# A change to a kernel

A Trainium2 kernel in Tile for eight cores. Each change is traced through the code before it is run; then its result is given, and at the end why.

## The inputs

From the reference program:

~~~python
kernel_name = 'mk_conv_preact_d2_conv_nchw256_4bc721'
~~~

The reference program's inputs, by name, type and shape, before any split over the cores:

~~~text
x: bfloat16 [8, 256, 64, 64]
L0_conv_w_qkv: bfloat16 [768, 256, 1, 1]
L0_conv_w_dw: bfloat16 [768, 1, 5, 5]
L0_conv_w_pw: bfloat16 [768, 8, 1, 1]
L0_conv_w_proj: bfloat16 [256, 512, 1, 1]
L1_conv_weight: bfloat16 [256, 256, 3, 3]
L1_conv_bias: bfloat16 [256]
~~~

## The kernel

This version passes the check below.

~~~python
import numpy as np
import ml_dtypes
import concourse.bass as bass
from concourse import mybir
from concourse.libnrt import PhysicalAddress
from concourse.replica_groups import get_dma_mask_from_physical, logical_to_physical_core_id
BF = mybir.dt.bfloat16
F16 = mybir.dt.float16
F32 = mybir.dt.float32
ALU = mybir.AluOpType
ACTF = mybir.ActivationFunctionType
E = mybir.EngineType
GN_EPS = 1e-5
ATT_EPS = 1e-15
POOLY = (2, 5)
def input_shard_spec():
    return {"x": (("core_a", "core_b", "hbm"), None, None, None)}
def _constants():
    p = np.arange(128)
    parts = []
    offs = {}
    def put(name, a):
        full = np.zeros((128, a.shape[1]), np.float32)
        full[: a.shape[0]] = a
        offs[name] = (sum(q.shape[1] for q in parts), a.shape[1])
        parts.append(full)
    put("ident", np.eye(128))
    gA = (p // 64) * 8 + p % 8
    put("mask1", (gA[:, None] == gA[None, :]).astype(np.float32))
    put("mask2", ((p[:, None] // 32 == p[None, :] // 32) & (p[:, None] % 4 == p[None, :] % 4)).astype(np.float32))
    put("sel2", (p[:, None] // 4 == np.arange(32)[None, :]).astype(np.float32))
    c64 = np.arange(64)
    put("selA", (c64[None, :] % 16 == gA[:, None]).astype(np.float32))
    put("selB", (c64[None, :] % 16 == p[:, None] // 8).astype(np.float32))
    for kind, g in enumerate((gA, p // 8)):
        for par in range(2):
            put(f"bc{kind}{par}", (p[:, None] % 32 == 16 * par + g[None, :]).astype(np.float32))
    q = np.arange(64)
    e = [((q[:, None] == q[None, :] // 8) & (q[None, :] % 8 == d)).astype(np.float32) for d in range(8)]
    s = [(q[:, None] == 8 * o + q[None, :] // 8).astype(np.float32) for o in range(8)]
    c2 = np.concatenate(e + s, 1).astype(ml_dtypes.bfloat16)
    cb = np.concatenate(parts, 1).astype(ml_dtypes.bfloat16)
    g8 = (p[:, None] // 8 == p[None, :] // 8).astype(np.float32) / 8
    s2 = (p[:, None] // 4 == np.arange(32)[None, :]).astype(np.float32)
    cf = np.concatenate([g8, s2], 1).astype(np.float32)
    return cb, offs, cf, c2
def kernel(tc, ins, outs):
    nc = tc.nc
    x, out = ins["x"], outs[0]
    wq_d, wd_d, wp_d = ins["L0_conv_w_qkv"], ins["L0_conv_w_dw"], ins["L0_conv_w_pw"]
    wj_d, w3_d, b3_d = ins["L0_conv_w_proj"], ins["L1_conv_weight"], ins["L1_conv_bias"]
    cb, offs, cf, c2 = _constants()
    cb_d = nc.inline_tensor(cb, name="cbf16")
    cf_d = nc.inline_tensor(cf, name="cf32")
    c2_d = nc.inline_tensor(c2, name="c2bf16")
    I32 = mybir.dt.int32
    alt = [0]
    def evac(o, i, relu=False, eng=None):
        if eng is None:
            alt[0] += 1
            eng = "v" if alt[0] % 2 else "s"
        if eng == "v":
            if relu:
                nc.vector.tensor_scalar(o, i, 0.0, None, ALU.max)
            else:
                nc.vector.tensor_copy(o, i)
        else:
            nc.scalar.activation(o, i, ACTF.Relu if relu else ACTF.Copy)
    keep = tc.sbuf_pool(name="keep", bufs=1)
    with keep as kp:
        CB = kp.tile([128, cb.shape[1]], BF, name="CB")
        CF = kp.tile([128, cf.shape[1]], F32, name="CF")
        xt = kp.tile([128, 2, 64, 64], BF, name="xt")
        W3 = kp.tile([128, 2, 9, 256], F16, name="W3")
        bias = kp.tile([128, 2], F32, name="bias")
        b16 = kp.tile([128, 2], BF, name="b16")
        WX = kp.tile([128, 4, 256], BF, name="WX")
        WPA = kp.tile([128, 2, 256], BF, name="WPA")
        WPB = kp.tile([128, 8, 256], BF, name="WPB")
        DEN = kp.tile([128, 4, 2, 32], BF, name="DEN")
        epsA = kp.tile([128, 1], F32, name="epsA")
        st1 = kp.tile([128, 2, 5, 6], F32, name="st1")
        sa1 = kp.tile([128, 2, 2], F32, name="sa1")
        mv1 = kp.tile([128, 2, 2], F32, name="mv1")
        st2 = kp.tile([128, 2, 2, 8], F32, name="st2")
        def C(name):
            o, w = offs[name]
            return CB[:, o:o + w]
        def xload(eng, kt, hf):
            eng.dma_start(out=xt[:, kt, hf * 16:(hf + 1) * 16, :], in_=x[0, kt * 128:(kt + 1) * 128, hf * 16:(hf + 1) * 16, :])
        xload(nc.scalar, 0, 3)
        xload(nc.sync, 0, 0)
        xload(nc.scalar, 0, 2)
        for kt, hf in ((0, 1), (1, 0), (1, 3), (1, 2), (1, 1)):
            xload(nc.sync, kt, hf)
        nc.vector.memset(epsA[:], ATT_EPS)
        nc.gpsimd.memset(DEN[:], 0.0)
        G1 = CF[:, 0:128]
        G4K = kp.tile([128, 128], F32, name="G4K")[:]
        def group_norm_affine(ps, w, sums, tag, n):
            nc.tensor.matmul(ps, lhsT=w, rhs=sums, start=True, stop=True)
            sm = kp.tile([128, 12], F32, name=f"sm{tag}")
            t, v, y, nm = (sm[:, 2 * i:2 * i + n] for i in (2, 3, 4, 5))
            g = sm[:, 0:2 * n]
            nc.vector.tensor_copy(g, ps)
            nc.vector.tensor_tensor(t, g[:, 0:n], g[:, 0:n], ALU.mult)
            nc.vector.scalar_tensor_tensor(v, g[:, n:2 * n], GN_EPS, t, ALU.add, ALU.subtract)
            nc.vector.tensor_scalar(v, v, GN_EPS, None, ALU.max)
            nc.vector.tensor_scalar(y.bitcast(I32), v.bitcast(I32), 1, None, ALU.logical_shift_right)
            nc.vector.tensor_scalar(y.bitcast(I32), y.bitcast(I32), -1, 0x5F375A86, ALU.mult, ALU.add)
            for _ in range(2):
                nc.vector.tensor_tensor(t, y, y, ALU.mult)
                nc.vector.scalar_tensor_tensor(t, t, -0.5, v, ALU.mult, ALU.mult)
                nc.vector.scalar_tensor_tensor(y, t, 1.5, y, ALU.add, ALU.mult)
            return g[:, 0:n], y, nm
        cwp = tc.sbuf_pool(name="cw", bufs=1, side="right")
        cw = cwp.__enter__()
        with tc.sbuf_pool(name="ph1", bufs=1) as p1, tc.sbuf_pool(name="big", bufs=10) as bg, \
                tc.psum_pool(name="ps", bufs=1) as pp:
            def pa(name):
                return pp.tile([128, 2, 512], F32, name=name, tag="pa", bufs=2)
            def pb(name, dt=F32):
                return pp.tile([128, 512 if dt == F32 else 1024], dt, name=name, tag="pb", bufs=4)
            def big(name, shape, dt=BF):
                return bg.tile(shape, dt, name=name, tag="big")
            WqT = cw.tile([128, 2, 6, 128], BF, name="WqT")
            WT = cw.tile([128, 48, 5, 8, 4], BF, name="WT")
            D = [cw.tile([128, 8, 8, 68], BF, name=f"D{i}") for i in range(4)]
            w3n = p1.tile([128, 256, 9], BF, name="w3n")
            dwT = cw.tile([128, 48, 5, 4], BF, name="dwT")
            pwT = cw.tile([128, 48, 8], BF, name="pwT")
            S = {}
            blocks = [(0, 0), (0, 1), (1, 0), (2, 0), (1, 1), (2, 1)]
            for b in blocks:
                S[b] = big(f"S{b[0]}{b[1]}", [128, 8, 8, 68])
            X = big("X", [128, 4386])
            Y = big("Y", [128, 4386])
            wqn = X[:, 0:1536].rearrange("p (t i) -> p t i", t=6)
            dw8 = X[0:8, 1536:3936].rearrange("p (s g e) -> p s g e", s=3, g=32)
            wjb = Y[:, 0:2048].rearrange("p (t f r) -> p t f r", t=2, r=4)
            CB2 = Y[0:64, 2048:3072].rearrange("p (t f) -> p t f", f=64)
            pwn = Y[0:32, 3072:3264]
            pT = Y[0:64, 3264:3360].rearrange("p (s g) -> p s g", s=3)
            wjn = Y[:, 3360:4384].rearrange("p (t f) -> p t f", t=2)
            Q = {}
            def midx(s, h):
                return s * 2 + h
            nc.gpsimd.dma_start(out=CB[:, 0:128], in_=cb_d[:, 0:128])
            nc.gpsimd.dma_start(out=CF[:], in_=cf_d[:, :])
            nc.sync.dma_start(out=wqn, in_=wq_d[:, :, 0, 0].rearrange("(t p) i -> p t i", p=128))
            nc.sync.dma_start(out=pwn, in_=wp_d[:, :, 0, 0].rearrange("(g f) c -> g (f c)", f=24))
            nc.sync.dma_start(out=CB2, in_=c2_d[:, :].rearrange("p (t f) -> p t f", f=64))
            dw5 = wd_d[:, 0, :, :].rearrange("(g s c) a b -> s c g (a b)", s=3, c=8)
            for s in range(3):
                nc.sync.dma_start(out=dw8[:, s], in_=dw5[s])
            nc.sync.dma_start(out=CB[:, 128:], in_=cb_d[:, 128:])
            nc.sync.dma_start(out=wjn, in_=wj_d[:, :, 0, 0].rearrange("(t p) f -> p t f", p=128))
            nc.sync.dma_start(out=b16[:], in_=b3_d[:].rearrange("(t p) -> p t", p=128))
            w3v = w3_d[:].rearrange("(t p) i a b -> t p (i a b)", p=128)
            nc.sync.dma_start(out=w3n[:].rearrange("p i a -> p (i a)"), in_=w3v[0])
            for b in blocks:
                v = S[b][:].rearrange("p r k x -> p (r k) x")
                nc.gpsimd.memset(v[:, :, 0:2], 0.0)
                nc.gpsimd.memset(v[:, :, 66:68], 0.0)
            for i, t in enumerate(D):
                nc.gpsimd.memset(t[:, :, 7 * (i % 2), :], 0.0)
            sink = p1.tile([128, 1536], BF, name="sink")[:]
            nc.gpsimd.tensor_scalar(G4K, G1, 1.0 / 4096, None, ALU.mult)
            order = tc.manual_schedule(engines={E.Activation, E.DVE, E.PE, E.SP})
            order.__enter__()
            nc.scalar.activation(sink[:, 0:1], epsA[:], ACTF.Ln)
            for kt in range(2):
                xin = xt[:, kt, 40:64, :].rearrange("p a b -> p (a b)")
                nc.scalar.activation(sink[:], xin, ACTF.Copy, scale=1.0 / 4096, accum_out=sa1[:, 0, kt:kt + 1])
                nc.scalar.activation(sink[:], xin, ACTF.Square, scale=1.0 / 64, accum_out=sa1[:, 1, kt:kt + 1])
            for (kt, c) in ((0, 0), (0, 1), (0, 2), (0, 3), (0, 4), (1, 0), (1, 1), (1, 4), (1, 2), (1, 3)):
                nc.vector.bn_stats(st1[:, kt, c, :], xt[:, kt, c * 8:(c + 1) * 8, :].rearrange("p a b -> p (a b)"))
                if (kt, c) == (1, 2):
                    nc.vector.bn_aggr(mv1[:, :, 0], st1[:, 0].rearrange("p a b -> p (a b)"))
            nc.vector.bn_aggr(mv1[:, :, 1], st1[:, 1].rearrange("p a b -> p (a b)"))
            msq = kp.tile([128, 2], F32, name="msq")
            nc.vector.tensor_tensor(msq[:], mv1[:, 0, :], mv1[:, 0, :], ALU.mult)
            nc.vector.tensor_tensor(mv1[:, 1, :], mv1[:, 1, :], msq[:], ALU.add)
            sums1 = kp.tile([128, 4], F32, name="sums1")
            nc.vector.scalar_tensor_tensor(sums1[:], mv1[:].rearrange("p a k -> p (a k)"), 5.0 / 8, sa1[:].rearrange("p a k -> p (a k)"), ALU.mult, ALU.add)
            ps1 = pb("gnps")
            mu, rs, nm = group_norm_affine(ps1[:, 0:4], G1, sums1[:], "1", 2)
            xn = [big(f"xn{kt}", [128, 8, 8, 64]) for kt in range(2)]
            for rp in range(4):
                for kt in range(2):
                    xv = xt[:, kt].rearrange("p (k r) x -> p k (r x)", r=8)[:, :, rp * 128:(rp + 1) * 128]
                    nc.vector.tensor_scalar(xn[kt][:].rearrange("p k r x -> p k (r x)")[:, :, rp * 128:(rp + 1) * 128], xv, mu[:, kt:kt + 1], rs[:, kt:kt + 1], ALU.subtract, ALU.mult)
            for kt in range(2):
                t = pb("tq", BF)
                for ti in range(6):
                    nc.tensor.transpose(t[:, ti * 128:(ti + 1) * 128], wqn[:, ti, kt * 128:(kt + 1) * 128], C("ident"))
                v = t[:, 0:768].rearrange("p (g q s c) -> p s g c q", g=4, q=8, s=3)
                w = WqT[:, kt].rearrange("p m (g c q) -> p (m g) c q", g=2, c=8)
                for s in range(3):
                    evac(w[:, s * 4:s * 4 + 4], v[:, s], eng="s")
            t = pb("tpt", BF)
            for s in range(3):
                nc.tensor.transpose(t[0:64, s * 32:s * 32 + 32], pwn[:, s * 64:s * 64 + 64], C("ident")[0:32, 0:32])
            evac(pT.rearrange("p s g -> p (s g)"), t[0:64, 0:96], eng="s")
            t = pb("tpw")
            for o in range(8):
                for gp in range(2):
                    nc.tensor.matmul(t[gp * 64:gp * 64 + 64, o * 48:o * 48 + 48].rearrange("p (m q) -> p m q", q=8), lhsT=CB2[:, 8 + o, :], rhs=pT.rearrange("p s (h g q) -> p g (s h) q", h=2, g=2)[:, gp], start=True, stop=True)
            evac(pwT[:].rearrange("p i o -> p o i"), t[:, 0:384].rearrange("p (o i) -> p o i", o=8), eng="s")
            dwv = dw8.rearrange("p s (h g q) (a b) -> p g (s h) q a b", h=2, g=2, a=5)
            for ry in range(4):
                t = pb("tdw")
                for gp in range(2):
                    for dy in range(5):
                        nc.tensor.matmul(t[gp * 64:gp * 64 + 64, 0:240].rearrange("p (m q x) -> p m q x", m=6, q=8), lhsT=CB2[0:8, ry + dy, :], rhs=dwv[:, gp, :, :, dy, :], start=(dy == 0), stop=(dy == 4))
                evac(dwT[:, :, :, ry], t[:, 0:240].rearrange("p (i x) -> p i x", i=48), eng="s")
            for m0_ in (0, 16, 32):
                for dx in range(5):
                    (nc.vector if m0_ == 0 else nc.gpsimd).tensor_tensor(WT[:, m0_:m0_ + 16, dx, :, :], dwT[:, m0_:m0_ + 16, dx, None, :].to_broadcast([128, 16, 8, 4]), pwT[:, m0_:m0_ + 16, :, None].to_broadcast([128, 16, 8, 4]), ALU.mult)
            def qkv(s, h):
                m = midx(s, h)
                for rp in range(4):
                    t = pa("qk")
                    for r2 in range(2):
                        for kt in range(2):
                            nc.tensor.matmul(t[:, r2, :].rearrange("p (k x) -> p k x", k=8), lhsT=WqT[:, kt, m, :], rhs=xn[kt][:, :, 2 * rp + r2, :], start=(kt == 0), stop=(kt == 1))
                    evac(S[s, h][:, 2 * rp:2 * rp + 2, :, 2:66].rearrange("p r k x -> p (r k) x"), t[:].rearrange("p r (k x) -> p (r k) x", k=8))
            qkv(0, 0)
            dq = [0]
            def relayout(s, h, pool=POOLY):
                ds = []
                sv = S[s, h][:].rearrange("p r k x -> p r (k x)")
                for cp in range(2):
                    d = D[dq[0] % 4]
                    dq[0] += 1
                    dv = d[:].rearrange("(i y) g k x -> y i g (k x)", y=8)
                    for yy in range(8):
                        eng = nc.gpsimd if yy in pool else nc.sync
                        if cp == 0:
                            src = sv[:, (yy - 2) % 8]
                            if yy >= 2:
                                eng.dma_start(out=dv[yy], in_=src)
                            else:
                                eng.dma_start(out=dv[yy][:, :, 68:544], in_=src[:, 0:476])
                        else:
                            src = sv[:, (yy + 2) % 8]
                            if yy < 6:
                                eng.dma_start(out=dv[yy], in_=src)
                            else:
                                eng.dma_start(out=dv[yy][:, :, 0:476], in_=src[:, 68:544])
                    ds.append(d)
                return ds
            DD = {}
            DD[0, 0] = relayout(0, 0, ())
            qkv(0, 1)
            DD[0, 1] = relayout(0, 1, ())
            qkv(1, 0)
            qkv(2, 0)
            order.__exit__(None, None, None)
            order = tc.manual_schedule(engines={E.PE, E.SP})
            order.__enter__()
            for ot in range(2):
                nc.gpsimd.tensor_copy(wjb[:, ot], wjn[:, ot, 256:512][:, :, None].to_broadcast([128, 256, 4]))
            for h in range(2):
                t = pb("tj", BF)
                for ot in range(2):
                    src = wjn[:, ot, h * 128:(h + 1) * 128].rearrange("p (g q e) -> p g e q", g=2, q=8)
                    wja = cw.tile([128, 2, 8, 8], BF, name="wja", bufs=2)
                    nc.gpsimd.tensor_copy(wja[:], src)
                    nc.tensor.transpose(t[:, ot * 128:(ot + 1) * 128], wja[:].rearrange("p g a b -> p (g a b)"), C("ident"))
                evac(WPA[:, h, :], t[:, 0:256], eng="s")
            for blk in range(8):
                h, gqh, gp = blk // 4, (blk // 2) % 2, blk % 2
                t = pb("tj2", BF)
                for ot in range(2):
                    c0 = (16 * h + gp * 8 + gqh * 4) * 8
                    nc.tensor.transpose(t[:, ot * 128:(ot + 1) * 128], wjb[:, ot, c0:c0 + 32, :].rearrange("p a b -> p (a b)"), C("ident"))
                evac(WPB[:, blk, :], t[:, 0:256], eng="s")
            A = {}
            def conv5(s, h, last=False):
                m = midx(s, h)
                a = big(f"A{s}{h}", [128, 4, 2, 512])
                A[s, h] = a
                for n in range(4):
                    cp, gqh = (n % 2, n // 2) if last else (n // 2, n % 2)
                    d = DD[s, h][cp]
                    if True:
                        t = pa("c5")
                        for dx in range(5):
                            for j in range(4):
                                for gp in range(2):
                                    nc.tensor.matmul(
                                        t[32 * j:32 * j + 32, gp, :].rearrange("p (k x) -> p k x", k=8),
                                        lhsT=WT[gp * 64:gp * 64 + 64, m * 8 + gqh * 4 + j, dx, :, :].rearrange("p o r -> p (o r)"),
                                        rhs=d[gp * 64:gp * 64 + 64, gqh * 4 + j, :, dx:dx + 64],
                                        start=(dx == 0), stop=(dx == 4))
                        evac(a[:, gqh * 2:gqh * 2 + 2, cp, :], t[:], relu=(s == 0))
                    yield
            def transposed(res, name, src_fn, relu, ones, n):
                w = 129 if ones else 128
                kt_ = big(name, [128, n, w])
                res.append(kt_)
                if ones:
                    nc.gpsimd.memset(kt_[:, :, 128:129], 1.0)
                for c0 in range(0, n, 8):
                    cn = min(8, n - c0)
                    t = pb("tt", BF)
                    for c in range(cn):
                        nc.tensor.transpose(t[:, c * 128:(c + 1) * 128], src_fn(c0 + c), C("ident"))
                    evac(kt_[:, c0:c0 + cn, 0:128], t[:, 0:cn * 128].rearrange("p (c f) -> p c f", f=128), relu=relu)
                    yield
            kcs = p1.tile([128, 16], F32, name="kcs")
            fold_bd = [p1.tile([128, 128], BF, name=f"bd{i}") for i in range(2)]
            fold_t1 = [p1.tile([128, 128], BF, name=f"t1{i}") for i in range(2)]
            def den_weights(i, sel, kc):
                for par in range(2):
                    nc.vector.tensor_scalar(DEN[:, i, par, 16 * par:16 * par + 16], C(sel)[:, 0:16], kc, None, ALU.mult)
            def attn_plain(h):
                def src(s):
                    v = S[s, h][:].rearrange("p r k x -> p (r k x)")
                    return lambda c: v[:, 128 * c:128 * c + 128]
                res = []
                yield from transposed(res, f"kT{h}", src(1), True, False, 34)
                yield from transposed(res, f"vT{h}", src(2), False, True, 34)
                kT, vT = res
                acc = pb("acc")
                for c in range(34):
                    nc.tensor.matmul(acc[:, 0:129], lhsT=kT[:, c, :], rhs=vT[:, c, 0:129], start=(c == 0), stop=(c == 33))
                bd, t1 = fold_bd[h], fold_t1[h]
                nc.vector.tensor_tensor(bd[:], acc[:, 0:128], C("mask1"), ALU.mult)
                kc = kcs[:, h:h + 1]
                nc.vector.tensor_copy(kc, acc[:, 128:129])
                den_weights(h, "selA", kc)
                yield
                t = pb("ft")
                nc.tensor.matmul(t[:, 0:128], lhsT=bd[:], rhs=C("ident"), start=True, stop=True)
                nc.scalar.activation(t1[:], t[:, 0:128], ACTF.Copy)
                yield
                t = pb("fw")
                nc.tensor.matmul(t[:, 0:256], lhsT=t1[:], rhs=WPA[:, h, :], start=True, stop=True)
                nc.scalar.activation(WX[:, h, :], t[:, 0:256], ACTF.Copy)
                yield
            AT = {}
            def agg_src(s, h):
                v = A[s, h][:].rearrange("p b c f -> p b (c f)")
                return lambda i: v[:, i // 8, (i % 8) * 128:(i % 8) * 128 + 128]
            def agg_k(h):
                AT[h] = []
                yield from transposed(AT[h], f"kTa{h}", agg_src(1, h), True, False, 32)
            def agg_v(h):
                yield from transposed(AT[h], f"vTa{h}", agg_src(2, h), False, True, 32)
            def agg_fold(h):
                kT, vT = AT[h]
                kq = pb("kq")
                bd = p1.tile([128, 4, 128], BF, name="bda", bufs=1)
                kc = kcs[:, 2 + h * 4:6 + h * 4]
                for b2 in range(2):
                    acc = pb("acc").rearrange("p (b f) -> p b f", b=2)
                    for b in range(2):
                        for c in range(8):
                            i = (2 * b2 + b) * 8 + c
                            nc.tensor.matmul(acc[:, b, 0:129], lhsT=kT[:, i, :], rhs=vT[:, i, 0:129], start=(c == 0), stop=(c == 7))
                    nc.vector.tensor_copy(kc[:, 2 * b2:2 * b2 + 2], acc[:, :, 128])
                    nc.vector.tensor_tensor(bd[:, 2 * b2:2 * b2 + 2], acc[:, :, 0:128], C("mask2")[:, None, :].to_broadcast([128, 2, 128]), ALU.mult)
                    yield
                for blk in range(4):
                    nc.tensor.matmul(kq[blk * 32:blk * 32 + 32, 0:1], lhsT=CF[:, 128:160], rhs=kc[:, blk:blk + 1], start=True, stop=True)
                t = pb("ft")
                for blk in range(4):
                    nc.tensor.matmul(t[:, blk * 32:blk * 32 + 32], lhsT=bd[:, blk], rhs=C("sel2"), start=True, stop=True)
                t1 = fold_t1[h]
                kd = kcs[:, 10 + h:11 + h]
                nc.vector.tensor_copy(kd, kq[:, 0:1])
                den_weights(2 + h, "selB", kd)
                nc.scalar.activation(t1[:], t[:, 0:128], ACTF.Copy)
                yield
                t = pb("fw")
                for blk in range(4):
                    nc.tensor.matmul(t[blk * 32:blk * 32 + 32, 0:256], lhsT=t1[:, blk * 32:blk * 32 + 32], rhs=WPB[:, h * 4 + blk, :], start=True, stop=True)
                nc.scalar.activation(WX[:, 2 + h, :], t[:, 0:256], ACTF.Copy)
                yield
            def q_back(h):
                Q[h] = big(f"Q{h}", [128, 8, 512])
                v = A[0, h][:].rearrange("(q y) b c f -> y b q c f", y=4)
                for blk in range(4):
                    for ry in range(4):
                        dst = Q[h][blk * 32:blk * 32 + 32, :, :].rearrange("p (c y) f -> y p c f", c=2)[ry]
                        (nc.sync if ry % 2 else nc.gpsimd).dma_start(out=dst, in_=v[ry, blk])
            def w3_prep(ot):
                for kt in range(2):
                    for t0, tn in ((0, 5), (5, 4)):
                        t = pb("t3", BF)
                        for tp in range(tn):
                            nc.tensor.transpose(t[:, tp * 128:(tp + 1) * 128], w3n[:, kt * 128:(kt + 1) * 128, t0 + tp], C("ident"))
                        nc.vector.tensor_scalar(W3[:, kt, t0:t0 + tn, ot * 128:(ot + 1) * 128], t[:, 0:tn * 128].rearrange("p (c f) -> p c f", f=128), 65504.0, -65504.0, ALU.min, ALU.max)
                        yield
            def attn_out_weights(i):
                h, kind = i % 2, i // 2
                q = [S[0, h][:, r, :, 2:66] if kind == 0 else Q[h][:, r, :].rearrange("p (k x) -> p k x", k=8) for r in range(8)]
                den = pb("den")
                for par in range(2):
                    for ct in range(4):
                        nc.tensor.matmul(den[32 * ct:32 * ct + 32, :].rearrange("p (k x) -> p k x", k=8), lhsT=DEN[:, i, par, :], rhs=q[2 * ct + par], start=(par == 0), stop=(par == 1))
                lnt = p1.tile([128, 512], F32, name="lnt", bufs=1)
                rec = p1.tile([128, 512], BF, name="rec", bufs=2)
                nc.scalar.activation(lnt[:], den[:], ACTF.Ln, bias=epsA[:, 0:1])
                nc.scalar.activation(rec[:], lnt[:], ACTF.Exp, scale=-1.0)
                if i == 3:
                    yield
                yield
                for par in range(2):
                    for ct in range(4):
                        r = 2 * ct + par
                        t = pb("bc")
                        nc.tensor.matmul(t[:], lhsT=C(f"bc{kind}{par}")[32 * ct:32 * ct + 32], rhs=rec[32 * ct:32 * ct + 32, :], start=True, stop=True)
                        if ct % 2:
                            c = p1.tile([128, 512], BF, name="bcs", bufs=2)
                            nc.scalar.activation(c[:], t[:], ACTF.Copy)
                            nc.vector.tensor_tensor(q[r], c[:].rearrange("p (k x) -> p k x", k=8), q[r], ALU.mult)
                        else:
                            nc.vector.tensor_tensor(q[r], t[:].rearrange("p (k x) -> p k x", k=8), q[r], ALU.mult)
                    yield
            def relu_q(h):
                v = S[0, h][:].rearrange("p r k x -> p (r k x)")
                nc.vector.tensor_scalar(v, v, 0.0, None, ALU.max)
            def run(*gens):
                gens = list(gens)
                while gens:
                    gens = [g for g in gens if next(g, 0) != 0]
            def chain(*gens):
                for g in gens:
                    yield from g
            def some(g, n):
                for _ in range(n):
                    if next(g, 0) == 0:
                        return
                    yield
            qkv(1, 1)
            qkv(2, 1)
            run(conv5(0, 0))
            DD[1, 0] = relayout(1, 0)
            q_back(0)
            run(conv5(0, 1), w3_prep(0))
            DD[2, 0] = relayout(2, 0)
            q_back(1)
            nc.sync.dma_start(out=w3n[:].rearrange("p i a -> p (i a)"), in_=w3v[1])
            run(attn_plain(0))
            relu_q(0)
            p1s = attn_plain(1)
            run(conv5(1, 0), some(p1s, 5))
            DD[1, 1] = relayout(1, 1)
            run(conv5(2, 0), p1s)
            DD[2, 1] = relayout(2, 1)
            relu_q(1)
            run(chain(agg_k(0), agg_v(0)), attn_out_weights(0))
            run(conv5(1, 1), chain(agg_fold(0), attn_out_weights(1)))
            run(conv5(2, 1, last=True), chain(agg_k(1), attn_out_weights(2)))
            run(agg_v(1))
            nc.scalar.activation(sink[:, 0:1], epsA[:], ACTF.Ln)
            w31 = w3_prep(1)
            run(agg_fold(1), chain(some(iter(()), 1), some(w31, 2)))
            cwp.__exit__(None, None, None)
            xpp = tc.sbuf_pool(name="xpp", bufs=1, side="right", reuse_waits="tile")
            xp = xpp.__enter__().tile([128, 2, 66, 68], F16, name="xp")
            for kt in range(2):
                nc.gpsimd.memset(xp[:, kt, 0, :], 0.0)
                nc.gpsimd.memset(xp[:, kt, 65, :], 0.0)
                nc.gpsimd.memset(xp[:, kt, 1:65, 0:2], 0.0)
                nc.gpsimd.memset(xp[:, kt, 1:65, 66:68], 0.0)
            rhs = [[S[0, 0][:, r, :, 2:66], S[0, 1][:, r, :, 2:66], Q[0][:, r, :], Q[1][:, r, :]] for r in range(8)]
            aow3 = attn_out_weights(3)
            PJ = {}
            def proj_mm(r, ot, i):
                if i == 0:
                    if PJ.get(ot, (None, 2))[1] == 2:
                        PJ[ot] = [pa("pj"), 0]
                    PJ[r, ot] = PJ[ot][0][:, PJ[ot][1], :]
                    PJ[ot][1] += 1
                t = PJ[r, ot]
                nc.tensor.matmul(t.rearrange("p (k x) -> p k x", k=8) if i < 2 else t, lhsT=WX[:, i, ot * 128:(ot + 1) * 128], rhs=rhs[r][i], start=(i == 0), stop=(i == 3))
            def proj_out(r, ot):
                t = PJ[r, ot]
                xv = xt[:, ot].rearrange("p (k r) x -> p r k x", r=8)[:, r]
                nc.vector.scalar_tensor_tensor(xv, t.rearrange("p (k x) -> p k x", k=8), 1.0, xv, ALU.mult, ALU.add, accum_out=st2[:, 0, ot, r:r + 1])
                nc.scalar.activation(sink[:, 0:512].rearrange("p (k x) -> p k x", k=8), xv, ACTF.Square, accum_out=st2[:, 1, ot, r:r + 1])
            def proj(r, ot):
                for i in range(4):
                    proj_mm(r, ot, i)
                proj_out(r, ot)
            fin = []
            def norm2(kt, ps2=None):
                sums2 = kp.tile([128, 2], F32, name=f"sums2{kt}")
                nc.vector.tensor_reduce(sums2[:], st2[:, :, kt, :], mybir.AxisListType.X, ALU.add)
                ps2 = pb("gnps2") if ps2 is None else ps2
                mu, rs, nm = group_norm_affine(ps2[:, 0:2], G4K, sums2[:], f"2{kt}", 1)
                def dve(r0, r1):
                    nc.vector.tensor_scalar(xp[:, kt, 1 + r0:1 + r1, 2:66], xt[:, kt, r0:r1, :], mu, rs, ALU.subtract, ALU.mult)
                dve(0, 9)
                dve(9, 17)
                def rest():
                    nc.vector.scalar_tensor_tensor(nm, mu, -1.0, rs, ALU.mult, ALU.mult)
                    dve(17, 33)
                    for r0, r1 in ((33, 49), (49, 64)):
                        nc.scalar.activation(xp[:, kt, 1 + r0:1 + r1, 2:66], xt[:, kt, r0:r1, :], ACTF.Identity, scale=rs, bias=nm)
                fin.append(rest)
            rows = (0, 2, 4, 6, 1, 3, 5, 7)
            def first_parts():
                for r in rows[:4]:
                    for i in range(3):
                        proj_mm(r, 0, i)
                    yield
            run(aow3, first_parts(), w31)
            for r in rows[:4]:
                proj_mm(r, 0, 3)
                proj_out(r, 0)
            for r in rows[4:]:
                proj(r, 0)
            order.__exit__(None, None, None)
            order = tc.manual_schedule(engines={E.PE, E.DVE})
            order.__enter__()
            for r in rows[:3]:
                proj(r, 1)
            norm2(0)
            for r in rows[3:]:
                proj(r, 1)
            fin[0]()
        with tc.sbuf_pool(name="ph2", bufs=1, reuse_waits="tile") as p2, tc.psum_pool(name="ps2", bufs=1, reuse_waits="tile") as pp:
            rc = p2.tile([128, 7, 8, 2, 512], BF, name="rc")
            ost = p2.tile([128, 8, 2, 512], BF, name="ost")
            units = [(c, 0, 2) for c in range(7)] + [(7, 0, 1), (7, 1, 2)]
            T = {}
            def conv3(u, kt):
                c, o0, o1 = units[u]
                if kt == 0:
                    T[u] = pp.tile([128, 2, 512], F32, name="c3", tag="pa", bufs=3)
                for ot in range(o0, o1):
                    for tp in range(9):
                        dy, dx = tp // 3, tp % 3
                        nc.tensor.matmul(T[u][:, ot, :].rearrange("p (a b) -> p a b", a=8), lhsT=W3[:, kt, tp, ot * 128:(ot + 1) * 128], rhs=xp[:, kt, 8 * c + dy:8 * c + dy + 8, 1 + dx:65 + dx], start=(kt == 0 and tp == 0), stop=(kt == 1 and tp == 8))
            conv3(0, 0)
            norm2(1, pp.tile([128, 512], F32, name="gnps3", tag="pb", bufs=1))
            fin[1]()
            conv3(1, 0)
            conv3(0, 1)
            order.__exit__(None, None, None)
            nc.vector.tensor_copy(bias[:], b16[:])
            with tc.collective(replica_groups=[list(range(8))], shared_outs=[rc[:]], sems=len(units)) as cc:
                for u, (c, o0, o1) in enumerate(units):
                    if u > 1:
                        conv3(u, 0)
                    if u > 0:
                        conv3(u, 1)
                    t = T[u]
                    q16 = p2.tile([128, 2, 512], F16, name="q16", bufs=2)
                    for ot in range(o0, o1):
                        nc.vector.tensor_scalar(q16[:, ot], t[:, ot], 65504.0, -65504.0, ALU.min, ALU.max)
                        nc.vector.scalar_tensor_tensor(ost[:, c, ot, :], q16[:, ot, :], bias[:, ot:ot + 1], xt[:, ot, 8 * c:8 * c + 8, :].rearrange("p a b -> p (a b)"), ALU.add, ALU.add)
                    for arm in tc.SwitchCoreId([E.Pool, E.SP]):
                        rank = arm.logical % 8
                        base = arm.logical - rank
                        if rank == 0:
                            if u == 0:
                                cc.wait_entry_barrier(synchronizes=[rc[:]])
                            tot = 0
                            for r in range(1, 8):
                                tp_ = logical_to_physical_core_id(base + r)
                                tot += bin(get_dma_mask_from_physical(tp_, arm.pa.phys)).count("1")
                            for ot in range(o0, o1):
                                nc.sync.dma_start(out=out[0, ot * 128:(ot + 1) * 128, 8 * c:8 * c + 8, :].rearrange("p a b -> p (a b)"), in_=ost[:, c, ot, :])
                            cc.wait_inc(cc.sems[u], tot, acquire=[rc[:, :, c, o0:o1]])
                            for ot in range(o0, o1):
                                nc.sync.dma_start(out=out[1:8, ot * 128:(ot + 1) * 128, 8 * c:8 * c + 8, :].rearrange("r p a b -> p r (a b)"), in_=rc[:, :, c, ot, :])
                        else:
                            tp_ = logical_to_physical_core_id(base)
                            pa_ = PhysicalAddress.from_phys(tp_, node_id=arm.pa.node_id)
                            mask = get_dma_mask_from_physical(arm.pa.phys, pa_.phys)
                            cc.remote_dma(rc[:, rank - 1, c, o0:o1], ost[:, c, o0:o1], remote_sem=cc.sems[u], pid=pa_.pnc, routing_id=pa_.rid, dma_engine_mask=mask)
        xpp.__exit__(None, None, None)
~~~

## The check

Each version is built for the chip and then run in the instruction-level simulator with its race detector on. The run must end, and the outputs must be finite and agree with the reference within bounds. A version can fail by a data race, a semaphore race, a deadlock, NaN or inf, wrong values, a read of memory that it has not written, or a refusal by the build. The simulator fills memory that was never written with NaN and refuses most reads of bytes that still belong to an earlier tile. Tile gives a tile its slot at its first write; tiles of one tag take their slots in the order in which the code first writes them, while other ready work may be reordered; a deadlock over slots is found when the kernel is built.

## Change 1, to the kernel above

~~~diff
--- before.py
+++ after.py
@@ -198,6 +198,23 @@
                 w = WqT[:, kt].rearrange("p m (g c q) -> p (m g) c q", g=2, c=8)
                 for s in range(3):
                     evac(w[:, s * 4:s * 4 + 4], v[:, s], eng="s")
+            def qkv(s, h):
+                m = midx(s, h)
+                for rp in range(4):
+                    if rp % 2 == 0:
+                        t2 = pa("qk")
+                        ts = [t2[:, 0, :], t2[:, 1, :]]
+                    else:
+                        ts = [pb("qk")[:] for r2 in range(2)]
+                    for r2 in range(2):
+                        for kt in range(2):
+                            nc.tensor.matmul(ts[r2].rearrange("p (k x) -> p k x", k=8), lhsT=WqT[:, kt, m, :], rhs=xn[kt][:, :, 2 * rp + r2, :], start=(kt == 0), stop=(kt == 1))
+                    if rp % 2 == 0:
+                        evac(S[s, h][:, 2 * rp:2 * rp + 2, :, 2:66].rearrange("p r k x -> p (r k) x"), t2[:].rearrange("p r (k x) -> p (r k) x", k=8))
+                    else:
+                        for r2 in range(2):
+                            evac(S[s, h][:, 2 * rp + r2, :, 2:66], ts[r2].rearrange("p (k x) -> p k x", k=8))
+            qkv(0, 0)
             t = pb("tpt", BF)
             for s in range(3):
                 nc.tensor.transpose(t[0:64, s * 32:s * 32 + 32], pwn[:, s * 64:s * 64 + 64], C("ident")[0:32, 0:32])
@@ -217,15 +234,6 @@
             for m0_ in (0, 16, 32):
                 for dx in range(5):
                     (nc.vector if m0_ == 0 else nc.gpsimd).tensor_tensor(WT[:, m0_:m0_ + 16, dx, :, :], dwT[:, m0_:m0_ + 16, dx, None, :].to_broadcast([128, 16, 8, 4]), pwT[:, m0_:m0_ + 16, :, None].to_broadcast([128, 16, 8, 4]), ALU.mult)
-            def qkv(s, h):
-                m = midx(s, h)
-                for rp in range(4):
-                    t = pa("qk")
-                    for r2 in range(2):
-                        for kt in range(2):
-                            nc.tensor.matmul(t[:, r2, :].rearrange("p (k x) -> p k x", k=8), lhsT=WqT[:, kt, m, :], rhs=xn[kt][:, :, 2 * rp + r2, :], start=(kt == 0), stop=(kt == 1))
-                    evac(S[s, h][:, 2 * rp:2 * rp + 2, :, 2:66].rearrange("p r k x -> p (r k) x"), t[:].rearrange("p r (k x) -> p (r k) x", k=8))
-            qkv(0, 0)
             dq = [0]
             def relayout(s, h, pool=POOLY):
                 ds = []
@@ -259,23 +267,28 @@
             order.__exit__(None, None, None)
             order = tc.manual_schedule(engines={E.PE, E.SP})
             order.__enter__()
-            for ot in range(2):
-                nc.gpsimd.tensor_copy(wjb[:, ot], wjn[:, ot, 256:512][:, :, None].to_broadcast([128, 256, 4]))
-            for h in range(2):
-                t = pb("tj", BF)
+            def proj_weights():
                 for ot in range(2):
-                    src = wjn[:, ot, h * 128:(h + 1) * 128].rearrange("p (g q e) -> p g e q", g=2, q=8)
-                    wja = cw.tile([128, 2, 8, 8], BF, name="wja", bufs=2)
-                    nc.gpsimd.tensor_copy(wja[:], src)
-                    nc.tensor.transpose(t[:, ot * 128:(ot + 1) * 128], wja[:].rearrange("p g a b -> p (g a b)"), C("ident"))
-                evac(WPA[:, h, :], t[:, 0:256], eng="s")
-            for blk in range(8):
-                h, gqh, gp = blk // 4, (blk // 2) % 2, blk % 2
-                t = pb("tj2", BF)
-                for ot in range(2):
-                    c0 = (16 * h + gp * 8 + gqh * 4) * 8
-                    nc.tensor.transpose(t[:, ot * 128:(ot + 1) * 128], wjb[:, ot, c0:c0 + 32, :].rearrange("p a b -> p (a b)"), C("ident"))
-                evac(WPB[:, blk, :], t[:, 0:256], eng="s")
+                    nc.gpsimd.tensor_copy(wjb[:, ot], wjn[:, ot, 256:512][:, :, None].to_broadcast([128, 256, 4]))
+                for h in range(2):
+                    t = pb("tj", BF)
+                    for ot in range(2):
+                        src = wjn[:, ot, h * 128:(h + 1) * 128].rearrange("p (g q e) -> p g e q", g=2, q=8)
+                        wja = cw.tile([128, 2, 8, 8], BF, name="wja", bufs=2)
+                        nc.gpsimd.tensor_copy(wja[:], src)
+                        nc.tensor.transpose(t[:, ot * 128:(ot + 1) * 128], wja[:].rearrange("p g a b -> p (g a b)"), C("ident"))
+                    evac(WPA[:, h, :], t[:, 0:256], eng="s")
+                    yield
+                for b2 in range(4):
+                    t = pb("tj2", BF)
+                    for b in range(2):
+                        blk = 2 * b2 + b
+                        h, gqh, gp = blk // 4, (blk // 2) % 2, blk % 2
+                        for ot in range(2):
+                            c0 = (16 * h + gp * 8 + gqh * 4) * 8
+                            nc.tensor.transpose(t[:, (b * 2 + ot) * 128:(b * 2 + ot + 1) * 128], wjb[:, ot, c0:c0 + 32, :].rearrange("p a b -> p (a b)"), C("ident"))
+                    evac(WPB[:, 2 * b2:2 * b2 + 2, :].rearrange("p b f -> p (b f)"), t[:, 0:512], eng="s")
+                    yield
             A = {}
             def conv5(s, h, last=False):
                 m = midx(s, h)
@@ -405,8 +418,8 @@
                 rec = p1.tile([128, 512], BF, name="rec", bufs=2)
                 nc.scalar.activation(lnt[:], den[:], ACTF.Ln, bias=epsA[:, 0:1])
                 nc.scalar.activation(rec[:], lnt[:], ACTF.Exp, scale=-1.0)
-                if i == 3:
-                    yield
+                yield
+                yield
                 yield
                 for par in range(2):
                     for ct in range(4):
@@ -437,28 +450,28 @@
                     yield
             qkv(1, 1)
             qkv(2, 1)
-            run(conv5(0, 0))
+            run(conv5(0, 0), proj_weights())
             DD[1, 0] = relayout(1, 0)
             q_back(0)
-            run(conv5(0, 1), w3_prep(0))
+            pl0 = attn_plain(0)
+            run(conv5(0, 1), pl0)
             DD[2, 0] = relayout(2, 0)
             q_back(1)
+            relu_q(0)
+            pl1 = attn_plain(1)
+            w30 = w3_prep(0)
+            run(some(pl1, 5), w30)
             nc.sync.dma_start(out=w3n[:].rearrange("p i a -> p (i a)"), in_=w3v[1])
-            run(attn_plain(0))
-            relu_q(0)
-            p1s = attn_plain(1)
-            run(conv5(1, 0), some(p1s, 5))
+            ao0 = attn_out_weights(0)
+            run(conv5(1, 0), some(chain(pl1, iter(())), 4), some(ao0, 4))
             DD[1, 1] = relayout(1, 1)
-            run(conv5(2, 0), p1s)
+            run(conv5(2, 0), chain(pl1, agg_k(0)), ao0)
             DD[2, 1] = relayout(2, 1)
             relu_q(1)
-            run(chain(agg_k(0), agg_v(0)), attn_out_weights(0))
-            run(conv5(1, 1), chain(agg_fold(0), attn_out_weights(1)))
-            run(conv5(2, 1, last=True), chain(agg_k(1), attn_out_weights(2)))
-            run(agg_v(1))
-            nc.scalar.activation(sink[:, 0:1], epsA[:], ACTF.Ln)
-            w31 = w3_prep(1)
-            run(agg_fold(1), chain(some(iter(()), 1), some(w31, 2)))
+            ao1 = attn_out_weights(1)
+            run(agg_v(0), some(ao1, 4))
+            run(conv5(1, 1), agg_fold(0), ao1)
+            run(conv5(2, 1, last=True), agg_k(1), attn_out_weights(2))
             cwp.__exit__(None, None, None)
             xpp = tc.sbuf_pool(name="xpp", bufs=1, side="right", reuse_waits="tile")
             xp = xpp.__enter__().tile([128, 2, 66, 68], F16, name="xp")
@@ -467,15 +480,22 @@
                 nc.gpsimd.memset(xp[:, kt, 65, :], 0.0)
                 nc.gpsimd.memset(xp[:, kt, 1:65, 0:2], 0.0)
                 nc.gpsimd.memset(xp[:, kt, 1:65, 66:68], 0.0)
+            run(agg_v(1))
+            nc.scalar.activation(sink[:, 0:1], epsA[:], ACTF.Ln)
+            w31 = w3_prep(1)
+            run(agg_fold(1), some(w31, 2))
             rhs = [[S[0, 0][:, r, :, 2:66], S[0, 1][:, r, :, 2:66], Q[0][:, r, :], Q[1][:, r, :]] for r in range(8)]
             aow3 = attn_out_weights(3)
             PJ = {}
             def proj_mm(r, ot, i):
                 if i == 0:
-                    if PJ.get(ot, (None, 2))[1] == 2:
-                        PJ[ot] = [pa("pj"), 0]
-                    PJ[r, ot] = PJ[ot][0][:, PJ[ot][1], :]
-                    PJ[ot][1] += 1
+                    n = rows.index(r)
+                    if ot == 1 and n not in (3, 4, 5, 6):
+                        PJ[r, ot] = pb("pj")[:]
+                    else:
+                        if n % 2 == ot:
+                            PJ[ot] = pa("pj")
+                        PJ[r, ot] = PJ[ot][:, (n - ot) % 2, :]
                 t = PJ[r, ot]
                 nc.tensor.matmul(t.rearrange("p (k x) -> p k x", k=8) if i < 2 else t, lhsT=WX[:, i, ot * 128:(ot + 1) * 128], rhs=rhs[r][i], start=(i == 0), stop=(i == 3))
             def proj_out(r, ot):
@@ -519,10 +539,15 @@
             order = tc.manual_schedule(engines={E.PE, E.DVE})
             order.__enter__()
             for r in rows[:3]:
-                proj(r, 1)
+                for i in range(4):
+                    proj_mm(r, 1, i)
             norm2(0)
             for r in rows[3:]:
-                proj(r, 1)
+                for i in range(4):
+                    proj_mm(r, 1, i)
+                proj_out(rows[rows.index(r) - 3], 1)
+            for r in rows[5:]:
+                proj_out(r, 1)
             fin[0]()
         with tc.sbuf_pool(name="ph2", bufs=1, reuse_waits="tile") as p2, tc.psum_pool(name="ps2", bufs=1, reuse_waits="tile") as pp:
             rc = p2.tile([128, 7, 8, 2, 512], BF, name="rc")
~~~

### Trace

1. The diff, hunk by hunk.
- `qkv` moves up, before the `tpt` transposes, and odd `rp` trips now use two one-bank `pb("qk")` tiles instead of one `pa`. `qkv(0, 0)` moves with it.
- The projection weights become a generator, `proj_weights()`. Its `tj2` tile now holds two blocks, so 512 BF columns.
- `attn_out_weights` yields three times after `rec` for every `i`.
- The main schedule is rebuilt with `pl0`, `pl1`, `w30`, `ao0` and `ao1` as shared generators. This touches tags `big` (10 slots), `pb` (4) and `pa` (2), and the tiles `DEN` and `WX`.
- `agg_v(1)`, `w31` and `agg_fold(1)` move after the `xp` memsets.
- `proj_mm` picks `pb` or `pa` by row index, and `proj_out` for `ot` 1 lags by three rows.

2. New `qkv`. At `rp` 0, `t2 = pa("qk")` is two banks and is evacuated as `t2[:]`. At `rp` 1, two `[128, 512]` F32 tiles of one bank each are written by two `kt` matmuls and evacuated to `S[s, h][:, 2 * rp + r2, :, 2:66]`, which is 8 by 64 elements. At `rp` 3 the rows are 6 and 7. All eight rows are covered. Each matmul pair has its own bank, so `start=(kt == 0)` clears nothing that belongs to another open group. `WqT` is evacuated just before and `xn` earlier still. Two of the four `pb` slots are open at once, and each is evacuated before the next trip. Closed.

3. `proj_weights`. At `b2` 0, `blk` is 0 and 1 and columns 0 to 511 are written. At `b2` 3, `blk` is 6 and 7. `WPB[:, 2 * b2:2 * b2 + 2, :]` flattens to 512, the width of `t[:, 0:512]`, in the same (blk, ot, f) order. It yields 2 + 4 = 6 times, and `run` exhausts it before `pl0` reads `WPA`. Closed.

4. Slots of `big`. `X` is free once `dw8` is read, `xn0` and `xn1` after `qkv(2, 1)`, and `Y` after `proj_weights`. Do `A00`, `Q0`, `A01`, `kT0` and `vT0` fit? The first four can take those slots, and `vT0` takes that of `A00`, which `q_back(0)` has read, or that of `S10`. Later, before `agg_v(0)`, the live tiles are at most `S00`, `S01`, `S21`, `Q0`, `Q1`, `A10`, `A20`, `kTa0`, and `vTa0` makes nine of ten. No slot cycle shows.

5. `pl1`, trip by trip. `attn_plain` yields 5 times for `kT` (chunk starts 0, 8, 16, 24, 32), 5 times for `vT`, then once each after the accumulation, `ft` and `fw`: 13 yields. `run(some(pl1, 5), w30)` consumes five. There `some` holds `pl1` directly, and its end only drops a reference, so `pl1` stays suspended.

6. The next use is `some(chain(pl1, iter(())), 4)`. Four trips bring `pl1` to its ninth yield, inside `transposed` for `vT1` with `c0` 24 done. The chain object is suspended at `yield from g` with `g` equal to `pl1`. What holds the chain? Only the local `g` of `some`. When `run` calls `some` a fifth time, `for _ in range(n)` ends and the frame goes, so the chain is finalised. Python closes a suspended generator on finalisation, and closing one suspended in `yield from` closes the inner generator as well. So `pl1` is closed after nine of thirteen yields, although the name still refers to it.

7. Consequence for `run(conv5(2, 0), chain(pl1, agg_k(0)), ao0)`. `yield from pl1` on a closed generator ends at once and `agg_k(0)` begins. These lines are therefore never traced for `h` 1: the last `vT1` chunk, the `acc` matmuls, `den_weights(h, "selA", kc)`, and `nc.scalar.activation(WX[:, h, :], t[:, 0:256], ACTF.Copy)`. Does another writer fill `WX[:, 1, :]`? `attn_plain(0)` writes index 0, and `agg_fold` writes `WX[:, 2 + h, :]`, indices 2 and 3. `WX` has no memset. Nothing writes index 1.

8. Readers of the missing data. `DEN` was cleared by `nc.gpsimd.memset(DEN[:], 0.0)`, so `DEN[:, 1]` is zero. `attn_out_weights(1)` then computes a zero denominator, `Ln` of 1e-15 and `Exp` of its negative, about 1e15, finite in bfloat16. That is a wrong but finite scaling of `S01`. In `first_parts`, `proj_mm(r, 0, 1)` reads `lhsT=WX[:, 1, 0:128]`. The tile has its slot through index 0, in pool `keep`, which is open from the start and whose bytes no earlier tile used. So this matmul reads bytes that were never written; they are filled with NaN.

9. Are the other shared generators safe? `some(ao0, 4)`, `some(ao1, 4)` and `some(w31, 2)` hold their generators directly, with a module-level name also alive, and only a reference drops. `ao0` gets 4 of 5 yields and then its remaining part. `chain(pl1, agg_k(0))` runs to exhaustion. Only the chain inside `some` does this.

10. `proj_mm`. For `ot` 0, even `n` opens a `pa`, with halves 0 and 1. For `ot` 1, `n` 0, 1 and 2 take `pb`, and `gnps2` takes the fourth slot. `n` 3 opens a `pa` at half 0, `n` 4 is half 1, and `n` 5 and 6 use a second one. `n` 7 takes a `pb` after `proj_out(rows[0], 1)` has been issued. The lagging `proj_out` covers `n` 0 to 4, then `rows[5:]` the rest. Each row is evacuated once.

11. `w3n`. `w30` is exhausted before the `w3v[1]` load is coded, so the new position keeps the right contents. `xp` is allocated after the last `conv5`, so the `cw` tiles are read before its pool reopens.

12. Weighing. Slots, banks and shapes close. The fault of steps 6 to 8 is fixed by Python when the kernel is traced, so it holds on every schedule. The first effect to be caught should be the projection matmul reading the unwritten `WX[:, 1, :]`. The zero denominator comes earlier but stays finite. If the simulator reports only the poison's spread, the same fault would show as NaN. The forecast is a read of memory that was never written.

Verdict before the run: it reads memory that it has not written, or goes out of bounds (chance of passing: 4 in 100).

### Result

The version read memory that it had not written, or went out of bounds.

~~~text
concourse.bass_interp.WorkerFailure: Worker process crashed during simulation: 1 (exit code 1), 2 (exit code 1), 3 (exit code 1), 4 (exit code 1), 5 (exit code 1), 6 (exit code 1), 7 (exit code 1), 8 (exit code 1)
Worker 1 raised RuntimeError: Attempt to read data for sbuf tensor WX_103 (id: 12) accessed memory that's uninitialized
(The other workers' errors are in this exception's `raised`, and on stderr.)
~~~

## Trying a fix

Steps 6 to 8 found this fault: all eight workers stop on WX_103, the tile WX, whose index 1 is never written because the chain inside some closes pl1. The repair must leave pl1 suspended after four trips, so some has to hold pl1 itself.

~~~diff
--- before.py
+++ after.py
@@ -464,5 +464,5 @@
             nc.sync.dma_start(out=w3n[:].rearrange("p i a -> p (i a)"), in_=w3v[1])
             ao0 = attn_out_weights(0)
-            run(conv5(1, 0), some(chain(pl1, iter(())), 4), some(ao0, 4))
+            run(conv5(1, 0), some(pl1, 4), some(ao0, 4))
             DD[1, 1] = relayout(1, 1)
             run(conv5(2, 0), chain(pl1, agg_k(0)), ao0)
~~~

With some holding pl1, its last four yields run before agg_k(0), so DEN[:, 1] and WX[:, 1, :] are filled before ao1 and the projection read them. The newly traced acc, ft and fw tiles are each evacuated before the next yield, and kT1 and vT1 are released before kTa0 needs a slot; ten big slots suffice. The remaining risk is a fault that the crash hid in the later row-lagged projection or the final phase. Chance of passing: 88 in 100.

The patched version passed the check.

The pass confirms that the unwritten read is gone and that no fault behind it shows; the patched version was not run on a chip. The patch cures the fault and gives up nothing of the change. "all eight workers stop on WX_103" reads too much: eight crashed, but only Worker 1's text names the tile. "some has to hold pl1 itself" is too strong: a chain kept under a live name would also leave `pl1` suspended.

## Why change 1 failed

The rule is Python's, not a skill page's: a generator finalised while suspended in `yield from` closes the inner one, whatever other names refer to it. Before the change, `some(p1s, 5)` held its generator directly, and the name `p1s` kept it alive for the next `run`.

A chip would give wrong values (not run): the projection would multiply by whatever SBUF held, and the all-zero `DEN[:, 1]` would mis-scale `S01`. The repair removes both.

The trace in hindsight. Steps 6 to 8 decided it; the counts of steps 5 and 6 (13 yields, nine consumed, hence four left) recount correctly. One slip, in step 9: "with a module-level name also alive". `ao0`, `ao1` and `w31` are locals of `kernel`; the conclusion that they survive stands. The result settles the doubt left in step 12: the simulator refused the read itself rather than reporting a later NaN. The pass of the patched version also settles, for the simulator, that the slots of step 4 suffice (not the exact count of nine) and that the `pb` and `pa` use of step 10 holds. The message names no reading instruction, but the matmul in `proj_mm` is the only reader of `WX`, so step 8's choice of the projection matmul holds.

To carry over. When a generator that traces instructions is resumed in parts, check what holds each wrapper: a temporary wrapper that is dropped while suspended in its `yield from` closes the inner generator and silently removes the rest of its instructions.
